# Warm-up matmuls at the start of the TensorE stream, and a four-slot FFN hidden ring whose residual subtraction is shared between VectorE and GpSimd

A Trainium2 kernel in raw Bass, reviewed for correctness before it was run.

## The reference

~~~python
import numpy as np
import jax
import jax.numpy as jnp
def _softmax(x, axis=-1):
    return jax.nn.softmax(x, axis=axis)
def _gelu(x):
    return jax.nn.gelu(x, approximate=True)
def _silu(x):
    return jax.nn.silu(x)
def _sigmoid(x):
    return jax.nn.sigmoid(x)
def _layernorm(x, axis=-1, eps=1e-05):
    m = jnp.mean(x, axis=axis, keepdims=True)
    v = jnp.var(x, axis=axis, keepdims=True)
    return (x - m) / jnp.sqrt(v + eps)
def _scatter_add(tgt, idx, src, axis=0):
    return tgt.at[idx].add(src)
def _segment_sum(src, seg, n):
    return jax.ops.segment_sum(src, seg, n)
kernel_name = 'mk_decoder_postln_d1_seqx_r4_ff873d'
def setup_inputs(seed: int=0):
    np.random.seed(seed)
    _w = jnp.asarray
    def _rec_inputs():
        import jax
        import jax.numpy as jnp
        _rk = jax.random.key(seed)
        x = -0.0003929 + 0.9999 * jax.random.normal(jax.random.fold_in(_rk, 1), (8, 112, 256), jnp.float32)
        _lenS = 112 - jax.random.randint(jax.random.fold_in(_rk, 7), (8,), 0, max(1, 112 // 4) + 1, jnp.int32)
        _lenS2 = 375 - jax.random.randint(jax.random.fold_in(_rk, 8), (8,), 0, max(1, 375 // 4) + 1, jnp.int32)
        _ctx_1024P = jax.random.normal(jax.random.fold_in(_rk, 11), (8, 16, 256), jnp.float32)
        _ctx_1024c = jax.random.dirichlet(jax.random.fold_in(_rk, 511), 0.3 * jnp.ones((16,), jnp.float32), (8, 375))
        _ctx_1024t = jnp.einsum('bsk,bkd->bsd', _ctx_1024c, _ctx_1024P)
        _ctx_1024t = _ctx_1024t * jax.lax.rsqrt(jnp.mean(jnp.square(_ctx_1024t)) + 1e-12) * 0.953939
        ctx_1024 = 4.13588e-05 + 0.999923 * (_ctx_1024t + 0.3 * jax.random.normal(jax.random.fold_in(_rk, 611), (8, 375, 256), jnp.float32))
        return (x, ctx_1024)
    x, ctx_1024 = _rec_inputs()
    def _L0_attn_setup():
        import jax, jax.numpy as jnp
        import numpy as np
        HEADS = 16
        key = jax.random.key(seed)
        ks = jax.random.split(key, 6)
        b, n, c = (4, 512, 256)
        h = 256
        s = 0.02
        return {'x': jax.random.normal(ks[0], (b, n, c), jnp.float32), 'Wq': jax.random.normal(ks[1], (h, c), jnp.float32) * s, 'Wk': jax.random.normal(ks[2], (h, c), jnp.float32) * s, 'Wv': jax.random.normal(ks[3], (h, c), jnp.float32) * s, 'Wout': jax.random.normal(ks[4], (c, h), jnp.float32) * s, 'bout': jnp.zeros((c,), jnp.float32)}
    _L0_attn_all = _L0_attn_setup()
    _L0_attn_in = {k: v for k, v in _L0_attn_all.items() if k in ('Wq', 'Wk', 'Wv', 'Wout', 'bout')}
    del _L0_attn_all
    def _L0_xattn_setup():
        import jax, jax.numpy as jnp
        import numpy as np
        key = jax.random.key(seed)
        k1, k2 = jax.random.split(key)
        B, L, V, D = (8, 512, 256, 256)
        hidden_states = jax.random.normal(k1, (B, L, D), dtype=jnp.float32)
        visual_hidden_state = jax.random.normal(k2, (B, V, D), dtype=jnp.float32)
        return {'hidden_states': hidden_states, 'visual_hidden_state': visual_hidden_state}
    _L0_xattn_all = _L0_xattn_setup()
    _L0_xattn_in = {k: v for k, v in _L0_xattn_all.items() if k in ()}
    del _L0_xattn_all
    def _L0_ffn_setup():
        import jax, jax.numpy as jnp
        import numpy as np
        EMB = 256
        FF = 4 * EMB
        def _ternary(w):
            scale = jnp.maximum(jnp.mean(jnp.abs(w)), 1e-08)
            w_t = jnp.clip(jnp.round(w / scale), -1.0, 1.0)
            return w + jax.lax.stop_gradient(w_t - w)
        key = jax.random.key(seed)
        kx, k1, k2, kb1, kb2 = jax.random.split(key, 5)
        x = jax.random.normal(kx, (4, 512, EMB), dtype=jnp.float32)
        lim1 = 1.0 / np.sqrt(EMB)
        lim2 = 1.0 / np.sqrt(FF)
        W1 = jax.random.uniform(k1, (FF, EMB), jnp.float32, -lim1, lim1)
        b1 = jax.random.uniform(kb1, (FF,), jnp.float32, -lim1, lim1)
        W2 = jax.random.uniform(k2, (EMB, FF), jnp.float32, -lim2, lim2)
        b2 = jax.random.uniform(kb2, (EMB,), jnp.float32, -lim2, lim2)
        return {'x': x, 'W1': W1, 'b1': b1, 'W2': W2, 'b2': b2}
    _L0_ffn_all = _L0_ffn_setup()
    _L0_ffn_in = {k: v for k, v in _L0_ffn_all.items() if k in ('W1', 'b1', 'W2', 'b2')}
    del _L0_ffn_all
    return {'x': x, 'ctx_1024': ctx_1024, 'L0_attn_Wq': _L0_attn_in['Wq'], 'L0_attn_Wk': _L0_attn_in['Wk'], 'L0_attn_Wv': _L0_attn_in['Wv'], 'L0_attn_Wout': _L0_attn_in['Wout'], 'L0_attn_bout': _L0_attn_in['bout'], 'L0_ffn_W1': _L0_ffn_in['W1'], 'L0_ffn_b1': _L0_ffn_in['b1'], 'L0_ffn_W2': _L0_ffn_in['W2'], 'L0_ffn_b2': _L0_ffn_in['b2']}
def reference(x, ctx_1024, L0_attn_Wq, L0_attn_Wk, L0_attn_Wv, L0_attn_Wout, L0_attn_bout, L0_ffn_W1, L0_ffn_b1, L0_ffn_W2, L0_ffn_b2):
    import jax
    import jax.numpy as jnp
    def _L0_attn_ref(x, Wq, Wk, Wv, Wout, bout):
        import jax, jax.numpy as jnp
        import numpy as np
        HEADS = 16
        b, n, c = x.shape
        m = HEADS
        d = Wq.shape[0] // m
        q = jnp.einsum('bnc,hc->bnh', x, Wq).reshape(b, n, m, d)
        k = jnp.einsum('bnc,hc->bnh', x, Wk).reshape(b, n, m, d)
        v = jnp.einsum('bnc,hc->bnh', x, Wv).reshape(b, n, m, d)
        scale = d ** (-0.25)
        weight = jnp.einsum('bimd,bjmd->bmij', q * scale, k * scale)
        weight = jax.nn.softmax(weight, axis=-1)
        a = jnp.einsum('bmij,bjmd->bimd', weight, v).reshape(b, n, m * d)
        return jnp.einsum('bnh,ch->bnc', a, Wout) + bout
    def _L0_xattn_ref(hidden_states, visual_hidden_state):
        import jax, jax.numpy as jnp
        import numpy as np
        scores = jnp.einsum('bld,bvd->blv', hidden_states, visual_hidden_state)
        probs = jax.nn.softmax(scores, axis=-1)
        return jnp.einsum('blv,bvd->bld', probs, visual_hidden_state)
    def _L0_ffn_ref(x, W1, b1, W2, b2):
        import jax, jax.numpy as jnp
        import numpy as np
        EMB = 256
        FF = 4 * EMB
        def _ternary(w):
            scale = jnp.maximum(jnp.mean(jnp.abs(w)), 1e-08)
            w_t = jnp.clip(jnp.round(w / scale), -1.0, 1.0)
            return w + jax.lax.stop_gradient(w_t - w)
        h = jnp.einsum('bsd,fd->bsf', x, _ternary(W1)) + b1
        h = jax.nn.gelu(h, approximate=False)
        out = jnp.einsum('bsf,df->bsd', h, _ternary(W2)) + b2
        return out
    x = _layernorm(x + _L0_attn_ref(x, L0_attn_Wq, L0_attn_Wk, L0_attn_Wv, L0_attn_Wout, L0_attn_bout), axis=-1)
    x = _layernorm(x + _L0_xattn_ref(x, ctx_1024), axis=-1)
    x = _layernorm(x + _L0_ffn_ref(x, L0_ffn_W1, L0_ffn_b1, L0_ffn_W2, L0_ffn_b2), axis=-1)
    return x
_drawn_inputs = setup_inputs
def setup_inputs(seed=0):
    import zlib
    import numpy as np
    out = dict(_drawn_inputs(seed))
    spreads = {'L0_attn_bout': (0.0, 0.1)}
    factors = {'L0_attn_Wq': 8.0, 'L0_attn_Wk': 8.0, 'L0_ffn_b1': 24.699, 'L0_ffn_b2': 64.0}
    for name, (base, spread) in spreads.items():
        noise = np.random.default_rng([zlib.crc32(name.encode()), seed]).standard_normal(out[name].shape)
        drawn = base * np.exp(spread * noise) if base else spread * noise
        out[name] = jnp.asarray(drawn.astype(out[name].dtype))
    for name, factor in factors.items():
        out[name] = (out[name] * factor).astype(out[name].dtype)
    return out
~~~

## The kernel before

This version passed the check below.

~~~python
from contextlib import ExitStack
import concourse.bass as bass
from concourse import mybir
F32 = mybir.dt.float32
F32R = mybir.dt.float32r
BF16 = mybir.dt.bfloat16
F16 = mybir.dt.float16
ALU = mybir.AluOpType
ACT = mybir.ActivationFunctionType
AX = mybir.AxisListType
P = 128
EPS = 1e-5
HEADS = 16
BANK = 512
Q_PARTS = (0, 1, 2, 0, 1, 0)
K_PARTS = (0, 0, 0, 1, 1, 2)
GROUPS = len(Q_PARTS)
Q_RUNS = ((0, 0, 3), (3, 0, 2), (5, 0, 1))
K_RUNS = ((0, 0, 1), (1, 0, 1), (2, 0, 2), (4, 1, 2))
PIECES = 8
STACKS = (2, 3, 3)
FFN = (3, 3, 2)
def order(batches, chunks):
    lag = [("Sa", 0), ("L1", 3), ("M", 1), ("F", 4), ("V", 2), ("L2", 4), ("Ta", 1), ("W", 2), ("C", 3),
           ("Tb", 1), ("A", 2), ("D", 3), ("G", 4), ("Sb", 0), ("B", 2), ("E", 3)]
    last = batches - 1
    ffn = {batches - 1: [("H", n) for n in range(0, 4)],
           batches: [("H", n) for n in range(4, chunks)] + [("I", 0)],
           batches + 1: [("L3", 0), ("I", 1), ("I", 2), ("L3", 1), ("H", chunks), ("L3", 2)] +
                        [("H", n) for n in range(chunks + 1, chunks + 4)],
           batches + 2: [("H", n) for n in range(chunks + 4, 2 * chunks)]}
    steps = [("K", 0), ("K", 1), ("U", 0), ("U", 1), ("K", 2)]
    y = h = 0
    u = 2
    for i in range(batches + 3):
        for s, l in lag:
            if 0 <= i - l < batches:
                steps.append((s, i - l))
            if i < 3 and s in ("M", "Sb"):
                steps.append(("U", u))
                u += 1
            if i > 4 and s in ("L2", "D", "B") and y < PIECES:
                steps.append(("Y", y))
                y += 1
        if i == 4:
            steps.append(("X", 0))
        steps += ffn.get(i, [])
    steps += [("F", last), ("I", 3), ("L2", last), ("I", 4), ("L3", 3), ("G", last), ("I", 5), ("L3", 4)]
    steps += [("H", 2 * chunks)] + [("L3", 5)] + [("H", n) for n in range(2 * chunks + 1, 3 * chunks)]
    steps += [("I", 6), ("I", 7), ("L3", 6), ("L3", 7)]
    return steps
def decoder_layer(nc, x, xT, ctx, ctxT, WqT, WkT, WvT, WoT, bo, W1T, b1, W2T, b2, out):
    NB, N, C = x.shape
    S = ctx.shape[1]
    FF = W1T.shape[1]
    D = C // HEADS
    CC = C // P
    FC = FF // P
    SP_ = 125
    SC = S // SP_
    HPC = P // D
    FT = max(FFN) * N
    KT = max(STACKS) * N
    FIRST = [sum(FFN[:g]) for g in range(len(FFN) + 1)]
    START = [sum(STACKS[:p]) for p in range(len(STACKS) + 1)]
    GROUP_OF = [g for g, size in enumerate(FFN) for _ in range(size)]
    CR = 4
    QUADS = HEADS // 4
    assert CC * P == C and SC * SP_ == S and max(FT, KT) <= BANK and FIRST[-1] == START[-1] == NB and 4 * N <= BANK and GROUPS * D <= P
    ORDER = order(NB, FC)
    with ExitStack() as ctx_:
        def sb(name, shape, dt=F32):
            return ctx_.enter_context(nc.sbuf_tensor(name, shape, dt))
        def sem(name):
            return ctx_.enter_context(nc.semaphore(name))
        x_sb = sb("x_sb", [N, NB, C])
        wo = sb("wo", [P, CC, C])
        t1 = sb("t1", [P, CC, FF], F16)
        t2 = sb("t2", [P, FC, C], F32R)
        wsum = sb("wsum", [P, 2]); thr = sb("thr", [P, 6])
        bo_bc = sb("bo_bc", [N, C]); b2_bc = sb("b2_bc", [N, C])
        b1_sb = sb("b1_sb", [P, FC])
        ctx_sb = sb("ctx_sb", [SP_, SC, CR, C])
        ctxT_sb = sb("ctxT_sb", [P, CC, CR, S])
        ones = sb("ones", [P, P]); identf = sb("identf", [P, P])
        identb = sb("identb", [P, P], BF16)
        half_neg = sb("half_neg", [P, 1])
        v_sb = sb("v_sb", [N, NB, HEADS, 32])
        mx = sb("mx", [N, 2, HEADS]); mcat = sb("mcat", [N, 2, 2 * HEADS], BF16)
        sel = sb("sel", [2 * HEADS, HEADS, N], BF16)
        mT = sb("mT", [2 * HEADS, 2, N], BF16)
        pT = sb("pT", [N, 2, HEADS, N])
        rden = sb("rden", [N, 2, HEADS]); a_sb = sb("a_sb", [N, 2, C])
        aT = sb("aT", [P, 2, CC, N])
        stats = sb("stats", [N, 3, 6]); mv = sb("mv", [N, 3, 2]); rstd = sb("rstd", [N, 3, 2])
        nmax = sb("nmax", [N, 2]); den = sb("den", [N, 2]); rdx = sb("rdx", [N, 2])
        with ExitStack() as early:
            def sbe(name, shape, dt=F32):
                return early.enter_context(nc.sbuf_tensor(name, shape, dt))
            qk = [sbe(f"qk{p}", [P, 2, 3 * CC, size * N], BF16) for p, size in enumerate(STACKS)]
            rest = sbe("rest", [P, 2, KT])
            wq = sbe("wq", [P, CC, C]); wk = sbe("wk", [P, CC, C])
            wv = sbe("wv", [P, CC, C]); xT_sb = sbe("xT_sb", [P, CC, NB * N])
        y = sb("y", [N, 3, C])
        x1 = sb("x1", [N, 3, C]); x1T = sb("x1T", [P, 2, CC, N])
        pv = sb("pv", [P, 2, 4 * N])
        px = sb("px", [N, 2, S]); pxT = sb("pxT", [SP_, 2, SC, N])
        x2 = sb("x2", [N, NB, C])
        x2h = sb("x2h", [P, CC, NB * N], F16); x2l = sb("x2l", [P, CC, NB * N], F16)
        h = sb("h", [P, 2, FT])
        o_sb = sb("o_sb", [N, 2, C])
        early_bytes = 4 * (CC * NB * N + 3 * CC * C + 2 * KT) + 3 * 2 * 2 * CC * NB * N
        late_bytes = 4 * (2 * 4 * N + 3 * C + 3 * C + 2 * CC * N + 2 * S + 2 * SC * N + NB * C + 2 * FT + 2 * C) \
            + 2 * 2 * CC * NB * N
        sb("gap", [P, max(early_bytes - late_bytes, 4) // 4 + 16])
        qs = [sb(f"qs{p}", [GROUPS * D, HEADS, size * N], BF16) for p, size in enumerate(STACKS)]
        ks = [sb(f"ks{p}", [GROUPS * D, HEADS, size * N], BF16) for p, size in enumerate(STACKS)]
        with ExitStack() as weights:
            w1 = weights.enter_context(nc.sbuf_tensor("w1", [P, CC * FF], F32))
            w2 = weights.enter_context(nc.sbuf_tensor("w2", [P, FC * C], F32))
            wtmp = weights.enter_context(nc.sbuf_tensor("wtmp", [P, CC * FF], F32))
        hh = sb("hh", [P, FC, FT], F32R); hl = sb("hl", [P, FC, FT], F32R)
        sb("weights_end", [P, 3 * CC * FF - 2 * FC * FT])
        parts = [nc.dram_tensor(f"parts{p}", (2, 3, D * HEADS, size * N), BF16, kind="Internal").ap()
                 for p, size in enumerate(STACKS)]
        banks = ctx_.enter_context(nc.psum_tensor("banks", [P, 8, BANK], F32))
        bank_s = [0, 1]
        bank_t = [2, 3]
        bank_tp = [4, 5]
        bank_mm = [6, 7]
        in_wq = sem("in_wq"); in_wk = sem("in_wk"); in_wv = sem("in_wv")
        in_xT = [sem(f"in_xT{p}") for p in range(len(STACKS))]
        in_ffn = sem("in_ffn"); in_x = sem("in_x"); in_wo = sem("in_wo")
        in_b1 = sem("in_b1")
        in_ctxT = [sem(f"in_ctxT{b}") for b in range(NB)]; in_ctx = [sem(f"in_ctx{b}") for b in range(NB)]
        const_ready = sem("const_ready"); const_step = sem("const_step")
        proj_done = sem("proj_done"); part1_done = sem("part1_done"); rest_done = sem("rest_done")
        part2_done = sem("part2_done"); part3_done = sem("part3_done")
        parted = [[sem(f"parted_{side}{p}") for side in "qk"] for p in range(len(STACKS))]
        sel_done = sem("sel_done")
        stacked = [sem(f"stacked{p}") for p in range(len(STACKS))]
        v_kept = sem("v_kept")
        wsum_done = sem("wsum_done"); thr_done = sem("thr_done")
        tern_step = sem("tern_step"); tern_done = sem("tern_done")
        xb_done = sem("xb_done")
        s_done = sem("s_done"); max_done = sem("max_done"); mcat_step = sem("mcat_step")
        mcat_done = sem("mcat_done")
        t_done = sem("t_done"); exp_done = sem("exp_done"); pv_kept = sem("pv_kept")
        rden_done = sem("rden_done")
        turned = sem("turned")
        tp_free = [sem("tp_free0"), sem("tp_free1")]
        mm_done = sem("mm_done")
        x2h_done = sem("x2h_done")
        y_done = sem("y_done"); bn_done = sem("bn_done"); var_done = sem("var_done")
        eps_done = sem("eps_done"); rstd_done = sem("rstd_done"); ln_done = sem("ln_done")
        nmax_done = sem("nmax_done"); px_done = sem("px_done"); rdx_done = sem("rdx_done")
        x2b_done = sem("x2b_done")
        hid_done = sem("hid_done"); gelu_done = sem("gelu_done"); hh_done = sem("hh_done"); hl_done = sem("hl_done")
        stored = [sem("stored0"), sem("stored1")]
        block = ctx_.enter_context(nc.Block())
        TURNS = [st for st in ORDER if st[0] in "MWXACEG"]
        RESULTS = [st for st in ORDER if st[0] in "UVBDFI"]
        SUMS = [st for st in ORDER if st[0] in "BFI"]
        ENDS = [st for st in ORDER if st[0] in ("L1", "L2", "L3")]
        SUM_OF = {"L1": "B", "L2": "F", "L3": "I"}
        END_OF = {s: l for l, s in SUM_OF.items()}
        def count(uses, stage, b):
            return uses.index((stage, b)) + 1
        def tp_of(stage, b):
            return banks[:, bank_tp[(count(TURNS, stage, b) - 1) % 2], :]
        def bank_of(stage, b):
            return (count(RESULTS, stage, b) - 1) % 2
        def piece(n):
            width = 2 * CC * FF // PIECES
            n %= PIECES // 2
            return slice(n * width, (n + 1) * width)
        def tp_read(eng, stage, b):
            use = count(TURNS, stage, b)
            eng.wait_ge(tp_free[(use - 1) % 2], (use + 1) // 2)
        def tp_freed(stage, b):
            return tp_free[(count(TURNS, stage, b) - 1) % 2]
        def quads(stage):
            return range(QUADS // 2) if stage[1] == "a" else range(QUADS // 2, QUADS)
        def cols(b):
            return slice(b * N, (b + 1) * N)
        def piece_cols(p):
            return slice(START[p] * N, START[p + 1] * N)
        def in_stack(stack, head, b):
            p = sum(b >= start for start in START[1:])
            return stack[p][:, head, (b - START[p]) * N:(b - START[p] + 1) * N]
        def parts_gone(eng):
            for p in range(len(STACKS)):
                for side in range(2):
                    eng.wait_ge(parted[p][side], 16)
        @block.sync
        def _(sp):
            xv = xT.rearrange("(c p) n -> p c n", p=P)
            sp.dma_start(wq[:, :, :], WqT.rearrange("(c p) n -> p c n", p=P)).then_inc(in_wq, 16)
            sp.dma_start(xT_sb[:, :, piece_cols(0)], xv[:, :, piece_cols(0)]).then_inc(in_xT[0], 16)
            sp.dma_start(wk[:, :, :], WkT.rearrange("(c p) n -> p c n", p=P)).then_inc(in_wk, 16)
            sp.dma_start(xT_sb[:, :, piece_cols(1)], xv[:, :, piece_cols(1)]).then_inc(in_xT[1], 16)
            sp.dma_start(wv[:, :, :], WvT.rearrange("(c p) n -> p c n", p=P)).then_inc(in_wv, 16)
            sp.dma_start(xT_sb[:, :, piece_cols(2)], xv[:, :, piece_cols(2)]).then_inc(in_xT[2], 16)
            def write_parts(p):
                for side in range(2):
                    sp.wait_ge(part3_done, CC * (2 * p + side + 1))
                    sp.dma_start(parts[p][side].rearrange("r (c p) n -> p (r c) n", p=P),
                                 qk[p][:, side, :, :]).then_inc(parted[p][side], 16)
            def read_stack(p):
                for side, (dst, runs) in enumerate(((qs[p], Q_RUNS), (ks[p], K_RUNS))):
                    sp.wait_ge(parted[p][side], 16)
                    rows = parts[p][side].rearrange("r (d h) n -> (r d) h n", d=D)
                    for group, part, length in runs:
                        sp.dma_start(dst[group * D:(group + length) * D, :, :],
                                     rows[part * D:(part + length) * D, :, :]).then_inc(stacked[p], 16)
            def load_context(b):
                if b >= CR:
                    sp.wait_ge(mm_done, count(RESULTS, "F", b - CR))
                sp.dma_start(ctxT_sb[:, :, b % CR, :],
                             ctxT[b].rearrange("(c p) s -> p c s", p=P)).then_inc(in_ctxT[b], 16)
                sp.dma_start(ctx_sb[:, :, b % CR, :],
                             ctx[b].rearrange("(c p) n -> p c n", p=SP_)).then_inc(in_ctx[b], 16)
            for stage, b in ORDER:
                if stage == "K":
                    write_parts(b)
                    if b < 2:
                        read_stack(b)
                    if b == 1:
                        sp.dma_start(wo[:, :, :], WoT.rearrange("(c p) n -> p c n", p=P)).then_inc(in_wo, 16)
                        sp.dma_start(x_sb[:, :, :], x.rearrange("b n c -> n b c")).then_inc(in_x, 16)
                        sp.dma_start(bo_bc[:, :], bo.partition_broadcast(N)).then_inc(in_x, 16)
                        sp.dma_start(b2_bc[:, :], b2.partition_broadcast(N)).then_inc(in_x, 16)
                        sp.dma_start(b1_sb[:, :], b1).then_inc(in_b1, 16)
                if stage == "Sa":
                    load_context(b)
                if stage == "Sa" and b == 1:
                    read_stack(2)
                if stage == "Sa" and b == 2:
                    sp.dma_start(w1[:, :].rearrange("p (c f) -> p c f", c=CC),
                                 W1T.rearrange("(c p) f -> p c f", p=P)).then_inc(in_ffn, 16)
                    sp.dma_start(w2[:, :].rearrange("p (c n) -> p c n", c=FC),
                                 W2T.rearrange("(c p) n -> p c n", p=P)).then_inc(in_ffn, 16)
                if stage == "L3":
                    sp.wait_ge(ln_done, count(ENDS, "L3", b))
                    sp.dma_start(out[b], o_sb[:, b % 2, :]).then_inc(stored[b % 2], 16)
            for k in range(2):
                sp.wait_ge(stored[k], 16 * (NB // 2))
        @block.gpsimd
        def _(pool):
            pool.memset(half_neg[:, :], -0.5).then_inc(const_ready, 1)
            pool.memset(ones[:, :], 1.0).then_inc(const_ready, 1)
            pool.memset(identf[:, :], 0.0).then_inc(const_step, 1)
            pool.memset(identb[:, :], 0.0).then_inc(const_step, 1)
            pool.wait_ge(const_step, 2)
            for ident in (identf, identb):
                pool.affine_select(out=ident[:, :], in_=ident[:, :], compare_op=ALU.not_equal, fill=1.0,
                                   base=0, pattern=[[-1, P]], channel_multiplier=1).then_inc(const_ready, 1)
            pool.memset(sel[:, :, :], 0.0).then_inc(sel_done, 1)
            for r in range(2):
                pool.wait_ge(sel_done, r + 1)
                pool.affine_select(out=sel[:, :, :], in_=sel[:, :, :], compare_op=ALU.not_equal, fill=-1.0,
                                   base=-r * HEADS, pattern=[[-1, HEADS], [0, N]],
                                   channel_multiplier=1).then_inc(sel_done, 1)
            pool.wait_ge(sel_done, 3)
            pool.memset(v_sb[:, :, :, D:], 0.0).then_inc(const_step, 1)
            pool.wait_ge(const_step, 3)
            pool.memset(v_sb[:, :, :, D:D + 1], 1.0).then_inc(const_ready, 1)
            pool.wait_ge(in_x, 48)
            pool.tensor_tensor(x_sb[:, :, :], x_sb[:, :, :],
                               bo_bc[:, :].unsqueeze(1).broadcast_to((N, NB, C)), ALU.add).then_inc(xb_done, 1)
            sums = 0
            for stage, b in ORDER:
                if stage in ("B", "F", "I"):
                    k = sums % 3
                    sums += 1
                    pool.wait_ge(var_done, sums)
                    pool.tensor_scalar(rstd[:, k, 0:1], mv[:, k, 1:2], EPS, None, ALU.add).then_inc(eps_done, 1)
                    pool.wait_ge(eps_done, sums)
                    pool.tensor_tensor(rstd[:, k, 1:2], rstd[:, k, 0:1], half_neg[0:N, :],
                                       ALU.pow).then_inc(rstd_done, 1)
                if stage == "G":
                    pool.wait_ge(turned, count(TURNS, "G", b))
                    pool.tensor_tensor(x2[:, b, :], x2[:, b, :], b2_bc[:, :], ALU.add).then_inc(x2b_done, 1)
        @block.scalar
        def _(act):
            def part2(p, i):
                side, c, n = i // CC, i % CC, 2 * CC * p + i
                act.wait_ge(rest_done, n + 1)
                act.activation(qk[p][:, side, CC + c, :], rest[:, n % 2, 0:STACKS[p] * N],
                               ACT.Copy).then_inc(part2_done, 1)
            for stage, b in ORDER:
                if stage == "K":
                    for i in range(2 * CC):
                        n = 2 * CC * b + i
                        act.wait_ge(proj_done, n + 1)
                        act.activation(qk[b][:, i // CC, i % CC, :],
                                       banks[:, n % 4, 0:STACKS[b] * N], ACT.Copy).then_inc(part1_done, 1)
                        if i:
                            part2(b, i - 1)
                    part2(b, 2 * CC - 1)
                if stage == "U":
                    if b == 0:
                        act.wait_ge(const_ready, 5)
                    act.wait_ge(mm_done, count(RESULTS, "U", b))
                    act.activation(v_sb[:, b, :, 0:D],
                                   banks[0:N, bank_mm[bank_of("U", b)], 0:C].rearrange("n (h d) -> n h d", d=D),
                                   ACT.Copy).then_inc(v_kept, 1)
                if stage in ("Sa", "Sb") and b == 4:
                    act.wait_ge(in_ffn, 32)
                    k, w = (0, w1) if stage == "Sa" else (1, w2)
                    if k:
                        act.wait_ge(wsum_done, 1)
                    act.activation(wtmp[:, :], w[:, :], ACT.Abs,
                                   accum_out=wsum[:, k:k + 1]).then_inc(wsum_done, 1)
                if stage in ("Ta", "Tb"):
                    for q in quads(stage):
                        n = QUADS * b + q
                        act.wait_ge(t_done, n + 1)
                        if b >= 2:
                            act.wait_ge(mm_done, count(RESULTS, "V", b - 2))
                        act.activation(pT[:, b % 2, 4 * q:4 * q + 4, :],
                                       banks[0:N, bank_t[n % 2], 0:4 * N].rearrange("k (h n) -> k h n", n=N),
                                       ACT.Exp, scale=float(D) ** -0.5).then_inc(exp_done, 1)
                if stage == "V":
                    act.wait_ge(mm_done, count(RESULTS, "V", b))
                    if b == 0:
                        parts_gone(act)
                    if b >= 2:
                        act.wait_ge(turned, count(TURNS, "W", b - 2))
                    act.activation(pv[:, b % 2, :], banks[:, bank_mm[bank_of("V", b)], 0:4 * N], ACT.Copy).then_inc(pv_kept, 1)
                if stage in ("A", "C"):
                    use = count(TURNS, stage, b)
                    act.wait_ge(turned, use)
                    if b >= 2:
                        act.wait_ge(mm_done, count(RESULTS, "B" if stage == "A" else "D", b - 2))
                    act.activation((aT if stage == "A" else x1T)[:, b % 2, :, :],
                                   tp_of(stage, b)[:, 0:CC * N].rearrange("p (c n) -> p c n", n=N),
                                   ACT.Copy).then_inc(tp_freed(stage, b), 1)
                if stage == "D":
                    act.wait_ge(nmax_done, b + 1)
                    if b >= 2:
                        act.wait_ge(turned, count(TURNS, "E", b - 2))
                        act.wait_ge(rdx_done, b - 1)
                    act.activation(px[:, b % 2, :], banks[0:N, bank_mm[bank_of("D", b)], 0:S], ACT.Exp,
                                   bias=nmax[:, b % 2:b % 2 + 1],
                                   accum_out=den[:, b % 2:b % 2 + 1]).then_inc(px_done, 1)
                if stage == "E":
                    act.wait_ge(turned, count(TURNS, "E", b))
                    if b >= 2:
                        act.wait_ge(mm_done, count(RESULTS, "F", b - 2))
                    act.activation(pxT[:, b % 2, :, :],
                                   tp_of(stage, b)[0:SP_, 0:SC * N].rearrange("p (c n) -> p c n", n=N),
                                   ACT.Copy).then_inc(tp_freed(stage, b), 1)
                if stage == "G":
                    act.wait_ge(turned, count(TURNS, "G", b))
                    if b == 0:
                        act.wait_ge(mm_done, count(RESULTS, "U", NB - 1))
                    act.activation(x2h[:, :, cols(b)],
                                   tp_of(stage, b)[:, 0:CC * N].rearrange("p (c n) -> p c n", n=N),
                                   ACT.Copy).then_inc(x2h_done, 1)
                if stage == "H":
                    if b == 0:
                        act.wait_ge(in_b1, 16)
                    act.wait_ge(hid_done, b + 1)
                    if b >= 2:
                        act.wait_ge(hl_done, b - 1)
                    tokens = FFN[b // FC] * N
                    act.activation(h[:, b % 2, 0:tokens], banks[:, bank_s[b % 2], 0:tokens], ACT.Gelu,
                                   bias=b1_sb[:, b % FC:b % FC + 1]).then_inc(gelu_done, 1)
        @block.vector
        def _(dve):
            def part3(p, i):
                side, c, n = i // CC, i % CC, 2 * CC * p + i
                dve.wait_ge(part2_done, n + 1)
                dve.tensor_tensor(qk[p][:, side, 2 * CC + c, :], rest[:, n % 2, 0:STACKS[p] * N],
                                  qk[p][:, side, CC + c, :], ALU.subtract).then_inc(part3_done, 1)
            sums = 0
            def statistics(k):
                dve.wait_ge(y_done, sums)
                dve.bn_stats(stats[:, k, :], y[:, k, :]).then_inc(bn_done, 1)
                dve.wait_ge(bn_done, sums)
                dve.bn_aggr(mv[:, k, :], stats[:, k, :]).then_inc(var_done, 1)
            for stage, b in ORDER:
                if stage == "K":
                    for i in range(2 * CC):
                        n = 2 * CC * b + i
                        dve.wait_ge(part1_done, n + 1)
                        if n >= 2:
                            dve.wait_ge(part3_done, n - 1)
                        dve.tensor_tensor(rest[:, n % 2, 0:STACKS[b] * N], banks[:, n % 4, 0:STACKS[b] * N],
                                          qk[b][:, i // CC, i % CC, :],
                                          ALU.subtract).then_inc(rest_done, 1)
                        if i:
                            part3(b, i - 1)
                    part3(b, 2 * CC - 1)
                if stage == "X":
                    dve.wait_ge(turned, count(TURNS, "X", 0))
                    dve.tensor_scalar(thr[:, 4:6], tp_of(stage, b)[:, 0:2], 1.0 / (C * FF), 1e-8,
                                      ALU.mult, ALU.max).then_inc(tp_freed(stage, b), 1)
                    tp_read(dve, "X", 0)
                    dve.tensor_scalar(thr[:, 0:2], thr[:, 4:6], 0.5, None, ALU.mult).then_inc(thr_done, 1)
                    dve.tensor_scalar(thr[:, 2:4], thr[:, 4:6], -0.5, None, ALU.mult).then_inc(thr_done, 1)
                if stage == "Y":
                    if b == 0:
                        dve.wait_ge(thr_done, 2)
                    n, cs = b // (PIECES // 2), piece(b)
                    w, t = (w1, t1) if n == 0 else (w2, t2)
                    if n:
                        dve.wait_ge(tern_done, b - PIECES // 2 + 1)
                    dve.tensor_scalar(wtmp[:, cs], w[:, cs], thr[:, 2 + n:3 + n], None,
                                      ALU.is_lt).then_inc(tern_step, 1)
                    dve.wait_ge(tern_step, b + 1)
                    dve.scalar_tensor_tensor(t[:, :, :].rearrange("p c n -> p (c n)")[:, cs], w[:, cs],
                                             thr[:, n:n + 1], wtmp[:, cs], ALU.is_gt,
                                             ALU.subtract).then_inc(tern_done, 1)
                if stage in ("Sa", "Sb"):
                    if b >= 2:
                        dve.wait_ge(mcat_done, b - 1)
                    for q in quads(stage):
                        n = QUADS * b + q
                        dve.wait_ge(s_done, n + 1)
                        dve.tensor_reduce(mx[:, b % 2, 4 * q:4 * q + 4],
                                          banks[0:N, bank_s[n % 2], 0:4 * N].rearrange("q (h k) -> q h k", k=N),
                                          AX.X, ALU.max).then_inc(max_done, 1)
                if stage == "Sb":
                    dve.wait_ge(max_done, QUADS * (b + 1))
                    dve.tensor_copy(mcat[:, b % 2, 0:HEADS], mx[:, b % 2, :]).then_inc(mcat_step, 1)
                    dve.wait_ge(mcat_step, b + 1)
                    dve.tensor_tensor(mcat[:, b % 2, HEADS:2 * HEADS], mx[:, b % 2, :],
                                      mcat[:, b % 2, 0:HEADS], ALU.subtract).then_inc(mcat_done, 1)
                if stage == "M":
                    dve.wait_ge(turned, count(TURNS, "M", b))
                    if b >= 2:
                        dve.wait_ge(t_done, QUADS * (b - 1))
                    dve.tensor_copy(mT[:, b % 2, :],
                                    tp_of(stage, b)[0:2 * HEADS, 0:N // 2].bitcast(BF16)).then_inc(tp_freed(stage, b), 1)
                if stage == "W":
                    av = tp_of(stage, b)[0:N, :].rearrange("n (h e) -> n h e", e=32)
                    dve.wait_ge(turned, count(TURNS, "W", b))
                    if b >= 2:
                        tp_read(dve, "W", b - 2)
                    dve.reciprocal(rden[:, b % 2, :], av[:, :, D]).then_inc(rden_done, 1)
                    if b >= 2:
                        dve.wait_ge(turned, count(TURNS, "A", b - 2))
                    dve.wait_ge(rden_done, b + 1)
                    dve.tensor_tensor(a_sb[:, b % 2, :].rearrange("n (h d) -> n h d", d=D), av[:, :, 0:D],
                                      rden[:, b % 2, :].unsqueeze(2).broadcast_to((N, HEADS, D)),
                                      ALU.mult).then_inc(tp_freed(stage, b), 1)
                if stage == "D":
                    dve.wait_ge(mm_done, count(RESULTS, "D", b))
                    if b >= 2:
                        dve.wait_ge(px_done, b - 1)
                    dve.tensor_reduce(nmax[:, b % 2:b % 2 + 1], banks[0:N, bank_mm[bank_of("D", b)], 0:S],
                                      AX.X, ALU.max, negate=True).then_inc(nmax_done, 1)
                if stage == "E":
                    dve.wait_ge(px_done, b + 1)
                    dve.reciprocal(rdx[:, b % 2:b % 2 + 1], den[:, b % 2:b % 2 + 1]).then_inc(rdx_done, 1)
                if stage in ("B", "F", "I"):
                    k = sums % 3
                    sums += 1
                    bank = bank_of(stage, b)
                    if sums == 1:
                        parts_gone(dve)
                    dve.wait_ge(mm_done, count(RESULTS, stage, b))
                    psum = banks[0:N, bank_mm[bank], 0:C]
                    if sums > 3:
                        dve.wait_ge(ln_done, count(ENDS, END_OF[SUMS[sums - 4][0]], SUMS[sums - 4][1]))
                    if stage == "B":
                        if b == 0:
                            dve.wait_ge(xb_done, 1)
                        dve.tensor_tensor(y[:, k, :], psum, x_sb[:, b, :], ALU.add).then_inc(y_done, 1)
                    if stage == "F":
                        dve.wait_ge(rdx_done, b + 1)
                        dve.scalar_tensor_tensor(y[:, k, :], psum, rdx[:, b % 2:b % 2 + 1], x1[:, b % 3, :],
                                                 ALU.mult, ALU.add).then_inc(y_done, 1)
                    if stage == "I":
                        dve.wait_ge(x2b_done, b + 1)
                        dve.tensor_tensor(y[:, k, :], psum, x2[:, b, :], ALU.add).then_inc(y_done, 1)
                    statistics(k)
                if stage in ("L1", "L2", "L3"):
                    use = count(SUMS, SUM_OF[stage], b)
                    k = (use - 1) % 3
                    dve.wait_ge(rstd_done, use)
                    if stage == "L1":
                        if b >= 3:
                            dve.wait_ge(turned, count(TURNS, "C", b - 3))
                        to = x1[:, b % 3, :]
                    if stage == "L2":
                        to = x2[:, b, :]
                    if stage == "L3":
                        if b >= 2:
                            dve.wait_ge(stored[b % 2], 16 * (b // 2))
                        to = o_sb[:, b % 2, :]
                    dve.tensor_scalar(to, y[:, k, :], mv[:, k, 0:1], rstd[:, k, 1:2], ALU.subtract,
                                      ALU.mult).then_inc(ln_done, 1)
                if stage == "G":
                    dve.wait_ge(x2h_done, b + 1)
                    if b == 0:
                        dve.wait_ge(mm_done, count(RESULTS, "U", NB - 1))
                    dve.tensor_tensor(x2l[:, :, cols(b)],
                                      tp_of(stage, b)[:, 0:CC * N].rearrange("p (c n) -> p c n", n=N),
                                      x2h[:, :, cols(b)], ALU.subtract).then_inc(tp_freed(stage, b), 1)
                if stage == "H":
                    g, f = b // FC, b % FC
                    tokens = FFN[g] * N
                    if b == 0:
                        dve.wait_ge(tern_done, PIECES)
                    elif f == 0:
                        dve.wait_ge(mm_done, count(RESULTS, "I", FIRST[g] - 1))
                    dve.wait_ge(gelu_done, b + 1)
                    dve.tensor_copy(hh[:, f, 0:tokens], h[:, b % 2, 0:tokens]).then_inc(hh_done, 1)
                    dve.wait_ge(hh_done, b + 1)
                    dve.tensor_tensor(hl[:, f, 0:tokens], h[:, b % 2, 0:tokens], hh[:, f, 0:tokens].bitcast(F32),
                                      ALU.subtract).then_inc(hl_done, 1)
        @block.tensor
        def _(pe):
            def bank_tp_ready(stage, b):
                use = count(TURNS, stage, b)
                if use > 2:
                    pe.wait_ge(tp_free[(use - 1) % 2], (use - 1) // 2)
            def bank_mm_ready(stage, b):
                use = count(RESULTS, stage, b)
                if use > 2:
                    last, lb = RESULTS[use - 3]
                    if last == "D":
                        pe.wait_ge(px_done, lb + 1)
                    elif last == "U":
                        pe.wait_ge(v_kept, lb + 1)
                    elif last == "V":
                        pe.wait_ge(pv_kept, lb + 1)
                    else:
                        pe.wait_ge(y_done, count(SUMS, last, lb))
                return banks[0:N, bank_mm[(use - 1) % 2], :]
            def turn(to, src, rows, parts):
                for c in range(parts):
                    w = src.shape[1] // parts
                    mm = pe.transpose(to[0:w, c * rows:(c + 1) * rows],
                                      src[:, c * w:(c + 1) * w], identf[0:rows, 0:rows])
                mm.then_inc(turned, 1)
            for stage, b in ORDER:
                if stage == "K":
                    pe.wait_ge(in_xT[b], 16)
                    for i in range(2 * CC):
                        n = 2 * CC * b + i
                        w, m = (wq, wk)[i // CC], i % CC
                        if b == 0 and m == 0:
                            pe.wait_ge((in_wq, in_wk)[i // CC], 16)
                        if n >= 4:
                            pe.wait_ge(rest_done, n - 3)
                        for c in range(CC):
                            mm = pe.matmul(banks[:, n % 4, 0:STACKS[b] * N], w[:, c, m * P:(m + 1) * P],
                                           xT_sb[:, c, piece_cols(b)], start=(c == 0), stop=(c == CC - 1))
                        mm.then_inc(proj_done, 1)
                if stage == "U":
                    if b == 0:
                        pe.wait_ge(in_wv, 16)
                    to = bank_mm_ready("U", b)
                    for c in range(CC):
                        mm = pe.matmul(to[:, 0:C], xT_sb[:, c, cols(b)], wv[:, c, :],
                                       start=(c == 0), stop=(c == CC - 1))
                    mm.then_inc(mm_done, 1)
                if stage == "X":
                    pe.wait_ge(wsum_done, 2)
                    bank_tp_ready("X", 0)
                    pe.matmul(tp_of(stage, b)[:, 0:2], ones[:, :], wsum[:, 0:2],
                              start=True, stop=True).then_inc(turned, 1)
                if stage in ("Sa", "Sb"):
                    if stage == "Sa" and b == 0:
                        pe.wait_ge(const_ready, 5)
                        pe.wait_ge(rest_done, 2 * CC * len(STACKS))
                    if stage == "Sa" and b in START:
                        pe.wait_ge(stacked[START.index(b)], 16 * (len(Q_RUNS) + len(K_RUNS)))
                    for q in quads(stage):
                        n = QUADS * b + q
                        if n >= 2:
                            pe.wait_ge(max_done, n - 1)
                        for j in range(4):
                            mm = pe.matmul(banks[0:N, bank_s[n % 2], j * N:(j + 1) * N],
                                           in_stack(qs, 4 * q + j, b), in_stack(ks, 4 * q + j, b),
                                           start=True, stop=True)
                        mm.then_inc(s_done, 1)
                if stage == "M":
                    pe.wait_ge(mcat_done, b + 1)
                    bank_tp_ready("M", b)
                    pe.transpose(tp_of(stage, b)[0:2 * HEADS, 0:N // 2].bitcast(BF16), mcat[:, b % 2, :],
                                 identb[0:N, 0:N]).then_inc(turned, 1)
                if stage in ("Ta", "Tb"):
                    if b == 0:
                        pe.wait_ge(sel_done, 3)
                    tp_read(pe, "M", b)
                    for q in quads(stage):
                        n = QUADS * b + q
                        if n >= 2:
                            pe.wait_ge(exp_done, n - 1)
                        for j in range(4):
                            to = banks[0:N, bank_t[n % 2], j * N:(j + 1) * N]
                            pe.matmul(to, in_stack(ks, 4 * q + j, b), in_stack(qs, 4 * q + j, b),
                                      start=True, stop=False)
                            mm = pe.matmul(to, sel[:, 4 * q + j, :], mT[:, b % 2, :],
                                           start=False, stop=True)
                        mm.then_inc(t_done, 1)
                if stage == "V":
                    pe.wait_ge(exp_done, QUADS * (b + 1))
                    pe.wait_ge(v_kept, b + 1)
                    bank_mm_ready("V", b)
                    for hd in range(HEADS):
                        r, j = hd // 4, hd % 4
                        mm = pe.matmul(banks[32 * j:32 * j + 32, bank_mm[bank_of("V", b)], r * N:(r + 1) * N],
                                       v_sb[:, b, hd, :], pT[:, b % 2, hd, :], start=True, stop=True)
                    mm.then_inc(mm_done, 1)
                if stage == "W":
                    pe.wait_ge(pv_kept, b + 1)
                    bank_tp_ready("W", b)
                    for r in range(HEADS // 4):
                        mm = pe.transpose(tp_of(stage, b)[0:N, r * P:(r + 1) * P],
                                          pv[:, b % 2, r * N:(r + 1) * N], identf[:, :])
                    mm.then_inc(turned, 1)
                if stage == "A":
                    tp_read(pe, "W", b)
                    bank_tp_ready("A", b)
                    turn(tp_of(stage, b), a_sb[:, b % 2, :], N, CC)
                if stage == "B":
                    tp_read(pe, "A", b)
                    if b == 0:
                        pe.wait_ge(in_wo, 16)
                    to = bank_mm_ready("B", b)
                    for c in range(CC):
                        mm = pe.matmul(to[:, 0:C], aT[:, b % 2, c, :], wo[:, c, :],
                                       start=(c == 0), stop=(c == CC - 1))
                    mm.then_inc(mm_done, 1)
                if stage == "C":
                    pe.wait_ge(ln_done, count(ENDS, "L1", b))
                    bank_tp_ready("C", b)
                    turn(tp_of(stage, b), x1[:, b % 3, :], N, CC)
                if stage == "D":
                    tp_read(pe, "C", b)
                    pe.wait_ge(in_ctxT[b], 16)
                    to = bank_mm_ready("D", b)
                    for c in range(CC):
                        mm = pe.matmul(to[:, 0:S], x1T[:, b % 2, c, :], ctxT_sb[:, c, b % CR, :],
                                       start=(c == 0), stop=(c == CC - 1))
                    mm.then_inc(mm_done, 1)
                if stage == "E":
                    pe.wait_ge(px_done, b + 1)
                    bank_tp_ready("E", b)
                    turn(tp_of(stage, b), px[:, b % 2, :], N, SC)
                if stage == "F":
                    tp_read(pe, "E", b)
                    pe.wait_ge(in_ctx[b], 16)
                    to = bank_mm_ready("F", b)
                    for c in range(SC):
                        mm = pe.matmul(to[:, 0:C], pxT[:, b % 2, c, :], ctx_sb[:, c, b % CR, :],
                                       start=(c == 0), stop=(c == SC - 1))
                    mm.then_inc(mm_done, 1)
                if stage == "G":
                    pe.wait_ge(ln_done, count(ENDS, "L2", b))
                    bank_tp_ready("G", b)
                    turn(tp_of(stage, b), x2[:, b, :], N, CC)
                if stage == "H":
                    g, f = b // FC, b % FC
                    if b == 0:
                        pe.wait_ge(max_done, QUADS * NB)
                        pe.wait_ge(tern_done, PIECES // 2)
                    tp_read(pe, "G", FIRST[g + 1] - 1)
                    if b >= 2:
                        pe.wait_ge(gelu_done, b - 1)
                    mms = [(c, part) for c in range(CC) for part in (x2h, x2l)]
                    for i, (c, part) in enumerate(mms):
                        mm = pe.matmul(banks[:, bank_s[b % 2], 0:FFN[g] * N], t1[:, c, f * P:(f + 1) * P],
                                       part[:, c, FIRST[g] * N:FIRST[g + 1] * N],
                                       start=(i == 0), stop=(i == len(mms) - 1))
                    mm.then_inc(hid_done, 1)
                if stage == "I":
                    to = bank_mm_ready("I", b)
                    if b == 0:
                        pe.wait_ge(tern_done, PIECES)
                    mms = [(f, part) for f in range(FC) for part in (hh, hl)]
                    for i, (f, part) in enumerate(mms):
                        g = GROUP_OF[b]
                        if b == FIRST[g]:
                            pe.wait_ge(hl_done, FC * g + f + 1)
                        mm = pe.matmul(to[:, 0:C], part[:, f, cols(b - FIRST[g])], t2[:, f, :],
                                       start=(i == 0), stop=(i == len(mms) - 1))
                    mm.then_inc(mm_done, 1)
    return nc
def kernel(**inputs):
    import numpy as np
    import concourse.bacc as bacc
    from concourse.bass_utils import run_bass_kernel_spmd
    a = {k: np.asarray(v) for k, v in inputs.items()}
    def turned(m):
        return np.ascontiguousarray(np.moveaxis(m, -1, -2))
    def by_depth(m):
        return np.moveaxis(m.reshape(HEADS, -1, m.shape[-1]), 0, 1).reshape(m.shape)
    x, ctx = a["x"], a["ctx_1024"]
    arrays = {
        "x": x,
        "xT": turned(x.reshape(-1, x.shape[-1])),
        "ctx": ctx,
        "ctxT": turned(ctx),
        "WqT": turned(by_depth(a["L0_attn_Wq"])), "WkT": turned(by_depth(a["L0_attn_Wk"])), "WvT": turned(a["L0_attn_Wv"]),
        "WoT": turned(a["L0_attn_Wout"]), "bo": a["L0_attn_bout"],
        "W1T": turned(a["L0_ffn_W1"]), "b1": turned(a["L0_ffn_b1"].reshape(-1, P)),
        "W2T": turned(a["L0_ffn_W2"]), "b2": a["L0_ffn_b2"],
    }
    arrays = {f"in_{k}": np.ascontiguousarray(v) for k, v in arrays.items()}
    nc = bacc.Bacc("TRN2", target_bir_lowering=False, num_devices=1)
    args = [nc.dram_tensor(k, v.shape, mybir.dt.from_np(v.dtype), kind="ExternalInput").ap()
            for k, v in arrays.items()]
    args.append(nc.dram_tensor("out", x.shape, F32, kind="ExternalOutput").ap())
    decoder_layer(nc, *args)
    r = run_bass_kernel_spmd(nc, [arrays], core_ids=[0])
    return r.results[0]["out"]
~~~

## The change

The change keeps the TensorE busy from the start with eight throwaway fp32 matmuls on a constant tile, so that its clock is up when the first projection arrives. In the FFN it deepens the GELU output ring `h` from two slots to four. The low-order residual `hl = h - hh` is split by parity: even chunks stay on VectorE and odd chunks go to GpSimd. One completion semaphore per engine replaces the single `hl_done`, and `ones` gets its own ready semaphore.

~~~diff
--- before.py
+++ after.py
@@ -16,8 +16,9 @@
 K_PARTS = (0, 0, 0, 1, 1, 2)
 GROUPS = len(Q_PARTS)
 Q_RUNS = ((0, 0, 3), (3, 0, 2), (5, 0, 1))
 K_RUNS = ((0, 0, 1), (1, 0, 1), (2, 0, 2), (4, 1, 2))
+WARM_UP = 8
 PIECES = 8
 STACKS = (2, 3, 3)
 FFN = (3, 3, 2)
 def order(batches, chunks):
@@ -64,8 +65,9 @@
     FIRST = [sum(FFN[:g]) for g in range(len(FFN) + 1)]
     START = [sum(STACKS[:p]) for p in range(len(STACKS) + 1)]
     GROUP_OF = [g for g, size in enumerate(FFN) for _ in range(size)]
     CR = 4
+    HR = 4
     QUADS = HEADS // 4
     assert CC * P == C and SC * SP_ == S and max(FT, KT) <= BANK and FIRST[-1] == START[-1] == NB and 4 * N <= BANK and GROUPS * D <= P
     ORDER = order(NB, FC)
     with ExitStack() as ctx_:
@@ -106,12 +108,12 @@
         pv = sb("pv", [P, 2, 4 * N])
         px = sb("px", [N, 2, S]); pxT = sb("pxT", [SP_, 2, SC, N])
         x2 = sb("x2", [N, NB, C])
         x2h = sb("x2h", [P, CC, NB * N], F16); x2l = sb("x2l", [P, CC, NB * N], F16)
-        h = sb("h", [P, 2, FT])
+        h = sb("h", [P, HR, FT])
         o_sb = sb("o_sb", [N, 2, C])
         early_bytes = 4 * (CC * NB * N + 3 * CC * C + 2 * KT) + 3 * 2 * 2 * CC * NB * N
-        late_bytes = 4 * (2 * 4 * N + 3 * C + 3 * C + 2 * CC * N + 2 * S + 2 * SC * N + NB * C + 2 * FT + 2 * C) \
+        late_bytes = 4 * (2 * 4 * N + 3 * C + 3 * C + 2 * CC * N + 2 * S + 2 * SC * N + NB * C + HR * FT + 2 * C) \
             + 2 * 2 * CC * NB * N
         sb("gap", [P, max(early_bytes - late_bytes, 4) // 4 + 16])
         qs = [sb(f"qs{p}", [GROUPS * D, HEADS, size * N], BF16) for p, size in enumerate(STACKS)]
         ks = [sb(f"ks{p}", [GROUPS * D, HEADS, size * N], BF16) for p, size in enumerate(STACKS)]
@@ -132,9 +134,9 @@
         in_xT = [sem(f"in_xT{p}") for p in range(len(STACKS))]
         in_ffn = sem("in_ffn"); in_x = sem("in_x"); in_wo = sem("in_wo")
         in_b1 = sem("in_b1")
         in_ctxT = [sem(f"in_ctxT{b}") for b in range(NB)]; in_ctx = [sem(f"in_ctx{b}") for b in range(NB)]
-        const_ready = sem("const_ready"); const_step = sem("const_step")
+        ones_ready = sem("ones_ready"); const_ready = sem("const_ready"); const_step = sem("const_step")
         proj_done = sem("proj_done"); part1_done = sem("part1_done"); rest_done = sem("rest_done")
         part2_done = sem("part2_done"); part3_done = sem("part3_done")
         parted = [[sem(f"parted_{side}{p}") for side in "qk"] for p in range(len(STACKS))]
         sel_done = sem("sel_done")
@@ -154,9 +156,9 @@
         y_done = sem("y_done"); bn_done = sem("bn_done"); var_done = sem("var_done")
         eps_done = sem("eps_done"); rstd_done = sem("rstd_done"); ln_done = sem("ln_done")
         nmax_done = sem("nmax_done"); px_done = sem("px_done"); rdx_done = sem("rdx_done")
         x2b_done = sem("x2b_done")
-        hid_done = sem("hid_done"); gelu_done = sem("gelu_done"); hh_done = sem("hh_done"); hl_done = sem("hl_done")
+        hid_done = sem("hid_done"); gelu_done = sem("gelu_done"); hh_done = sem("hh_done"); hl_done = [sem("hl_done0"), sem("hl_done1")]
         stored = [sem("stored0"), sem("stored1")]
         block = ctx_.enter_context(nc.Block())
         TURNS = [st for st in ORDER if st[0] in "MWXACEG"]
         RESULTS = [st for st in ORDER if st[0] in "UVBDFI"]
@@ -246,10 +248,10 @@
             for k in range(2):
                 sp.wait_ge(stored[k], 16 * (NB // 2))
         @block.gpsimd
         def _(pool):
+            pool.memset(ones[:, :], 1.0).then_inc(ones_ready, 1)
             pool.memset(half_neg[:, :], -0.5).then_inc(const_ready, 1)
-            pool.memset(ones[:, :], 1.0).then_inc(const_ready, 1)
             pool.memset(identf[:, :], 0.0).then_inc(const_step, 1)
             pool.memset(identb[:, :], 0.0).then_inc(const_step, 1)
             pool.wait_ge(const_step, 2)
             for ident in (identf, identb):
@@ -277,8 +279,14 @@
                     pool.tensor_scalar(rstd[:, k, 0:1], mv[:, k, 1:2], EPS, None, ALU.add).then_inc(eps_done, 1)
                     pool.wait_ge(eps_done, sums)
                     pool.tensor_tensor(rstd[:, k, 1:2], rstd[:, k, 0:1], half_neg[0:N, :],
                                        ALU.pow).then_inc(rstd_done, 1)
+                if stage == "H" and b % 2 == 1:
+                    g, f = b // FC, b % FC
+                    tokens = FFN[g] * N
+                    pool.wait_ge(hh_done, b + 1)
+                    pool.tensor_tensor(hl[:, f, 0:tokens], h[:, b % HR, 0:tokens],
+                                       hh[:, f, 0:tokens].bitcast(F32), ALU.subtract).then_inc(hl_done[1], 1)
                 if stage == "G":
                     pool.wait_ge(turned, count(TURNS, "G", b))
                     pool.tensor_tensor(x2[:, b, :], x2[:, b, :], b2_bc[:, :], ALU.add).then_inc(x2b_done, 1)
         @block.scalar
@@ -299,9 +307,9 @@
                             part2(b, i - 1)
                     part2(b, 2 * CC - 1)
                 if stage == "U":
                     if b == 0:
-                        act.wait_ge(const_ready, 5)
+                        act.wait_ge(const_ready, 4)
                     act.wait_ge(mm_done, count(RESULTS, "U", b))
                     act.activation(v_sb[:, b, :, 0:D],
                                    banks[0:N, bank_mm[bank_of("U", b)], 0:C].rearrange("n (h d) -> n h d", d=D),
                                    ACT.Copy).then_inc(v_kept, 1)
@@ -361,12 +369,12 @@
                 if stage == "H":
                     if b == 0:
                         act.wait_ge(in_b1, 16)
                     act.wait_ge(hid_done, b + 1)
-                    if b >= 2:
-                        act.wait_ge(hl_done, b - 1)
+                    if b >= HR:
+                        act.wait_ge(hl_done[b % 2], (b - HR) // 2 + 1)
                     tokens = FFN[b // FC] * N
-                    act.activation(h[:, b % 2, 0:tokens], banks[:, bank_s[b % 2], 0:tokens], ACT.Gelu,
+                    act.activation(h[:, b % HR, 0:tokens], banks[:, bank_s[b % 2], 0:tokens], ACT.Gelu,
                                    bias=b1_sb[:, b % FC:b % FC + 1]).then_inc(gelu_done, 1)
         @block.vector
         def _(dve):
             def part3(p, i):
@@ -507,12 +515,13 @@
                         dve.wait_ge(tern_done, PIECES)
                     elif f == 0:
                         dve.wait_ge(mm_done, count(RESULTS, "I", FIRST[g] - 1))
                     dve.wait_ge(gelu_done, b + 1)
-                    dve.tensor_copy(hh[:, f, 0:tokens], h[:, b % 2, 0:tokens]).then_inc(hh_done, 1)
-                    dve.wait_ge(hh_done, b + 1)
-                    dve.tensor_tensor(hl[:, f, 0:tokens], h[:, b % 2, 0:tokens], hh[:, f, 0:tokens].bitcast(F32),
-                                      ALU.subtract).then_inc(hl_done, 1)
+                    dve.tensor_copy(hh[:, f, 0:tokens], h[:, b % HR, 0:tokens]).then_inc(hh_done, 1)
+                    if f % 2 == 0:
+                        dve.wait_ge(hh_done, b + 1)
+                        dve.tensor_tensor(hl[:, f, 0:tokens], h[:, b % HR, 0:tokens],
+                                          hh[:, f, 0:tokens].bitcast(F32), ALU.subtract).then_inc(hl_done[0], 1)
         @block.tensor
         def _(pe):
             def bank_tp_ready(stage, b):
                 use = count(TURNS, stage, b)
@@ -536,8 +545,11 @@
                     w = src.shape[1] // parts
                     mm = pe.transpose(to[0:w, c * rows:(c + 1) * rows],
                                       src[:, c * w:(c + 1) * w], identf[0:rows, 0:rows])
                 mm.then_inc(turned, 1)
+            pe.wait_ge(ones_ready, 1)
+            for _ in range(WARM_UP):
+                pe.matmul(banks[:, bank_t[1], 0:P], ones[:, :], ones[:, :], start=True, stop=True)
             for stage, b in ORDER:
                 if stage == "K":
                     pe.wait_ge(in_xT[b], 16)
                     for i in range(2 * CC):
@@ -565,9 +577,9 @@
                     pe.matmul(tp_of(stage, b)[:, 0:2], ones[:, :], wsum[:, 0:2],
                               start=True, stop=True).then_inc(turned, 1)
                 if stage in ("Sa", "Sb"):
                     if stage == "Sa" and b == 0:
-                        pe.wait_ge(const_ready, 5)
+                        pe.wait_ge(const_ready, 4)
                         pe.wait_ge(rest_done, 2 * CC * len(STACKS))
                     if stage == "Sa" and b in START:
                         pe.wait_ge(stacked[START.index(b)], 16 * (len(Q_RUNS) + len(K_RUNS)))
                     for q in quads(stage):
@@ -677,9 +689,9 @@
                     mms = [(f, part) for f in range(FC) for part in (hh, hl)]
                     for i, (f, part) in enumerate(mms):
                         g = GROUP_OF[b]
                         if b == FIRST[g]:
-                            pe.wait_ge(hl_done, FC * g + f + 1)
+                            pe.wait_ge(hl_done[f % 2], (FC * g + f) // 2 + 1)
                         mm = pe.matmul(to[:, 0:C], part[:, f, cols(b - FIRST[g])], t2[:, f, :],
                                        start=(i == 0), stop=(i == len(mms) - 1))
                     mm.then_inc(mm_done, 1)
     return nc
~~~

## The check

The check is the build for the chip, then a run in the instruction-level simulator with its race detector on. The run must end, and the outputs must be finite and agree with the reference within bounds. The ways it can end:

A. it passes
B. a data race: two accesses to the same memory (SBUF, PSUM or DRAM) that nothing orders, a PSUM bank conflict among them
C. a semaphore race: a wait that different increments can meet, or an increment or clear that is not ordered with a wait and can change what the wait sees
D. deadlock or hang: instructions wait on each other for ever, whether the build finds the cycle, the simulator stops, or the run times out
E. NaN or inf turns up in an output or on the way
F. wrong values: finite, but they differ from the reference by more than the check allows
G. a read of memory that was never written or still holds another tile's data, or an access out of bounds
H. the build refuses the kernel: no space, an operand or instruction that the hardware rules do not allow, or a check of the builder such as low-precision accumulation
I. the chip stops the program with an error

## The review, before the run

**`const_ready` recount.** `ones` no longer increments it. The remaining increments are `half_neg`, `identf`, `identb` and the last `v_sb` memset, which makes four. Both waits, in ScalarE "U" and TensorE "Sa", now read 4. `ones` has two users, the warm-up and stage "X". Both come after `pe.wait_ge(ones_ready, 1)` in TensorE order.

**Warm-up bank.** The eight matmuls write `banks[:, bank_t[1], 0:P]`, which is bank 3, each with `start=True`. No engine reads that result. The next writer of bank 3 is projection n=3, also with `start=True`, on the same in-order engine. Its readers are ScalarE, which waits on `proj_done` ≥ 4, and VectorE, which follows it through `part1_done`. No other engine touches PSUM before then, so there is no bank conflict and no stale accumulation.

**`h` ring.** ScalarE writes slot b%4 and, for b ≥ 4, waits `hl_done[b % 2]` ≥ (b-4)//2+1. Chunk b-4 has the same parity and is exactly that increment: b=4 needs 1 from VectorE, and b=5 needs 1 from GpSimd. The `hh` copy also reads the slot. For odd chunks GpSimd waits `hh_done` ≥ b+1 before subtracting, so `hl_done[1]` covers both reads. For even chunks VectorE waits the same value itself.

**Parity agreement.** GpSimd tests `b % 2 == 1` and VectorE tests `f % 2 == 0`. FC is 8, so b and f have the same parity. Each of the 24 chunks is handled once, giving 12 increments per semaphore. Each semaphore has a single engine incrementing it, so no wait can be met by another engine's increment.

**TensorE "I".** The wait `hl_done[f % 2]` ≥ (8g+f)//2+1 is right at both ends: g=0, f=0 gives 1, and g=2, f=7 gives 12. It covers `hh` as well, through `hh_done`.

**Reuse of `hh`/`hl` across groups.** VectorE waits for `mm_done` of the previous group's last "I" at f=0. GpSimd has no such wait, but its `hh_done` ≥ b+1 can only be met after VectorE passed that point. The same chain covers the alias of `hl` with `w2` and `wtmp`, because VectorE waits `tern_done` ≥ PIECES before chunk 0.

**Deadlock.** GpSimd walks the same ORDER. Its new wait needs the same step's `hh`, which needs GELU, which needs the hidden matmul. The `h` ring's backward edge is to chunk b-4. VectorE's waits on GpSimd (`xb_done`, `rstd_done`, `x2b_done`) refer to earlier work, so no cycle forms.

**SBUF overlay.** Early buffers total 37504 bytes per partition. Late ones grow from 37304 to 39992, and the formula uses `HR * FT`. The gap becomes 17 words and `qs` still starts past both sets. Only `h` and what follows it move. Counted without padding, `h` now spans offsets 32568 to 37944, over `xT_sb` (30336 to 37504). ScalarE waited for the last "U" at "G" of batch 0, long before "H" 0, so slots 2 and 3 are safe. `o_sb` no longer overlaps anything early.

**Space.** Tensors before the overlay take about 89.4 KB, the overlay with its gap 40.1 KB, `qs`/`ks` 57344 bytes and the weights 24576 bytes. That is about 211.3 to 211.6 thousand bytes with padding. The Trainium skill's SBUF page gives about 208 KiB usable, or 212992 bytes. It fits with little more than 1 KB left.

**Numerics and reads.** The subtraction is still fp32, with `hh` read as F32 and `hl` stored as F32R. Every chunk writes `0:tokens` and reads the same columns. All operands are in SBUF, which GpSimd can reach.

**Least trusted place.** The GpSimd `tensor_tensor` that writes an F32R tile deserves the least trust, with the tight SBUF total next. VectorE already wrote this dtype, but this is the first GpSimd instruction here to do so. No stated rule forbids it.

Chances: A 87%, B 3%, C 1%, D 1%, E 1%, F 1%, G 1%, H 4%, I 1%.

Forecast: A.

## The result

The version passed the check.

## Why

The unchanged code passed the same check in the version before, so the question is what the change adds, moves or reorders. The pass agrees with the review's tracing of each changed place. No run with a part left out is shown, so the slips named below are not run.

**The split of `hl`.** Chunks b run from 0 to 23. GpSimd takes `b % 2 == 1` and VectorE takes `f % 2 == 0`. FC is 8, so b and f share parity and each chunk has exactly one owner. Each owner increments its own semaphore 12 times. TensorE waits for `hl_done[f % 2]` at `(FC * g + f) // 2 + 1`, which is 1 at g=0, f=0 and 12 at g=2, f=7. The old threshold `FC * g + f + 1` on a parity semaphore would ask for up to 24 out of 12, which is a hang. One shared semaphore would let one engine's increment stand in for the other's.

**Reading `hh` on another engine.** VectorE no longer waits for its own copy on odd chunks. GpSimd waits instead: `pool.wait_ge(hh_done, b + 1)`. TensorE reads odd `hh` after `hl_done[1]`, so it inherits the order through GpSimd. Without that wait the subtraction would race with the copy.

**Reuse of `h`.** GELU b writes slot b % 4 after `act.wait_ge(hl_done[b % 2], (b - HR) // 2 + 1)`. For b=4 and b=5 this asks for one increment each, those of chunks 0 and 1. For b=23 it asks for 10, which is chunk 19. Each such increment follows both reads of the slot. For b=20 to 23, whose steps follow chunks 16 to 19 with no other edge back to them, a threshold one lower would leave the overwrite unordered with the last subtraction. Earlier chunks also have other edges, such as H 8 following I 0 in TensorE order.

**Reuse of `hh` and `hl` between groups.** Only VectorE waits on `mm_done` for the last "I" of the previous group. GpSimd follows it through `hh_done`. The same chain covers the first writes of `hl` over `w2` and `wtmp`, because VectorE has waited for `tern_done` at PIECES.

**Constants.** Moving `ones` to `ones_ready` leaves four increments on `const_ready`, and both waits now read 4. A leftover 5 could never be met.

**Warm-up.** All eight matmuls write bank 3 with `start=True` and are never read. Projection n=3 overwrites the bank on the same engine, again starting fresh. `pe.wait_ge(ones_ready, 1)` keeps TensorE from reading `ones` before it is written.

**Space.** By count the late buffers reach 39992 bytes per partition and the total is about 211.3 thousand bytes before padding. The build accepted it. The `HR * FT` term is not what keeps the overlay safe: with the old term the gap would be 66 words instead of 17, and `qs` would still start past both sets.

The evidence does not give the size of the numerical margin or the exact SBUF left after padding. It also does not show whether the change makes the kernel faster.

## On a chip

A simulator pass does not show that eight warm-up matmuls are long enough to raise the TensorE clock; the Trainium skill's page "TensorE: Matmul & The Clock Gate" puts that at about 3.4 µs of sustained activity. It also leaves open on a chip what a GpSimd instruction writes into an F32R tile, since nothing shown covers that.

## The review in hindsight

The forecast was right. The deciding step was to match every wait on the two `hl_done` semaphores to the one chunk it must cover: 12 increments each, with thresholds from 1 to 12. The review then followed `hh_done` as the edge by which GpSimd inherits the group-reuse order it never waits for itself. It also recounted `const_ready`, and it closed the warm-up bank by naming the next writer and its readers.

The place it trusted least, a GpSimd instruction writing an F32R tile, was accepted by the build and gave values within bounds. One point is thin: the review lists the `HR * FT` term among the overlay checks without saying that the overlay would have stood with the old term too. Another sentence is too wide: ScalarE and VectorE may read banks 0 to 2 before projection n=3 is done, so "No other engine touches PSUM before then" holds for bank 3, which is what the argument needs. Neither point affected the forecast.

## What to carry to other kernels

When work on one buffer is split between two engines, give each engine its own completion semaphore and recompute every threshold against that engine's own count. Then check that the new engine inherits each ordering the old one had, as GpSimd does here through `hh_done`. When an increment moves to another semaphore, recount every wait on the one it left.
